# A change to a kernel

A Trainium2 kernel in raw Bass for eight cores. Each change is traced through the code before it is run; then its result is given, and at the end why.

## The inputs

The reference program's inputs, by name, type and shape, before any split over the cores:

~~~text
L0_attn_a_x: float32 [8, 2048, 1024]
L0_attn_a_Wq: float32 [1024, 1024]
L0_attn_a_Wk: float32 [1024, 1024]
L0_attn_a_Wv: float32 [1024, 1024]
L0_attn_b_norm1_w: float32 [1024]
L0_attn_b_Wq: float32 [1024, 1024]
L0_attn_b_Wk: float32 [1024, 1024]
L0_attn_b_Wv: float32 [1024, 1024]
L0_attn_b_beta_w: float32 [1024, 1]
L0_attn_b_beta_b: float32 [1]
L0_attn_b_Wo: float32 [1024, 1024]
L0_attn_b_alpha_logit: float32 [1024]
L0_attn_b_norm2_w: float32 [1024]
L0_attn_b_w_gate: float32 [1024, 2048]
L0_attn_b_w_up: float32 [1024, 2048]
L0_attn_b_w_down: float32 [2048, 1024]
L0_ffn_w_router: float32 [1024]
L0_ffn_W1: float32 [1024, 4096]
L0_ffn_b1: float32 [4096]
L0_ffn_W2: float32 [4096, 1024]
L0_ffn_b2: float32 [1024]
~~~

## The kernel

This version passes the check below. Parts that the changes do not touch are left out, as marked.

~~~python
import numpy as np
import ml_dtypes
from contextlib import ExitStack
import concourse.bass as bass
import concourse.mybir as mybir
from concourse.bass_utils import run_bass_kernel_spmd
F32 = mybir.dt.float32
BF16 = mybir.dt.bfloat16
I32 = mybir.dt.int32
AF = mybir.ActivationFunctionType
ALU = mybir.AluOpType
AX = mybir.AxisListType.X
BF = ml_dtypes.bfloat16
P = 128
B = 8
T = 2048
D = 1024
# ... lines 18 to 21 left out
NT = T // P
ND = D // P
# ... lines 24 to 37 left out
    ii = np.arange(P)[None, :]
# ... lines 39 to 58 left out
SIGNALS = [
# ... lines 60 to 69 left out
    [('a_wvdiag', 1), ('ab_asig', 1), ('ab_m_htr', 16)],
    [('a_wvmm', 1), ('ab_hem', 16), ('ab_m_hev', 16)],
    [('a_ld0', 128), ('ab_htr', 16), ('ab_m_rstd', 4)],
    [('a_ld1', 128), ('ab_hev', 16), ('ab_m_ms', 5)],
# ... lines 74 to 81 stand in the diff
    [('a_ownev', 16), ('ab_ssv', 1)],
    [('a_qmm', 16), ('ab_P0', 4)],
# ... lines 84 to 112 left out
    [('ab_uev0', 16)],
    [('ab_uev1', 16)],
# ... lines 115 to 131 stand in the diff
    [('ab_pk2', 64)],
    [('ab_pk3', 64)],
# ... lines 134 to 175 left out
    [('ab_xst1', 16)],
    [('ab_xst2', 16)],
    [('ab_xst3', 16)],
# ... lines 179 to 184 stand in the diff
    [('ld_fb1', 16)],
    [('ab_m_pow', 1)],
]
class Mem:
# ... lines 189 to 191 left out
    def sb(self, name, shape, dtype):
        return self.es.enter_context(self.nc.sbuf_tensor(name, list(shape), dtype))
    def ps(self, name, shape, dtype=F32):
        return self.es.enter_context(self.nc.psum_tensor(name, list(shape), dtype))
def build_nc():
# ... lines 197 to 199 left out
    wD = {}
    for nm, shape in [('aWq', [D, D]), ('aWk', [D, D]), ('aWv', [D, D]), ('f_router', [1, D]), ('fW1', [D, FF]), ('fb1', [P, FF // P]), ('fW2', [FF, D]), ('fb2', [1, D]), ('b_n1', [P, D // P]), ('bWq', [D, D]), ('bWk', [D, D]), ('bWv', [D, D]), ('b_betaw', [P, D // P]), ('b_betab', [1, 1]), ('bWo', [D, D]), ('b_alpha', [P, D // P]), ('b_n2', [P, D // P]), ('b_gate', [D, HID]), ('b_up', [D, HID]), ('b_down', [HID, D])]:
        wD[nm] = nc.dram_tensor(nm, shape, F32, kind='ExternalInput').ap()
    cD = {}
    for nm, arr in consts.items():
        dt = BF16 if arr.dtype == BF else F32
        cD[nm] = nc.dram_tensor('c_' + nm, list(arr.shape), dt, kind='ExternalInput').ap()
# ... lines 207 to 216 left out
def emit(b, consts, cD, wD, x_all, out, sel_dram, upd_dram, y_dram):
# ... lines 218 to 226 left out
    def sem(name):
        return handles[name]
    def at(name, count):
        return bases[name] + count
    def total(name):
        return totals[name]
# ... lines 233 to 235 left out
    x_tok = b.sb('x_tok', (P, NT * D), F32)
    cS = {}
    for nm, arr in consts.items():
        dt = BF16 if arr.dtype == BF else F32
        cS[nm] = b.sb('cs_' + nm, arr.shape, dt)
    st = {nm: b.sb('st_' + nm, (P, NT), F32) for nm in ['rstd', 'nmr', 'rstd1']}
    ag2 = b.sb('st_ag2', (P, 2 * NT), F32)
    yag = b.sb('yst_ag', (P, 256), F32)
# ... lines 244 to 262 left out
    bn12 = mv[:, 0:12 * NT]
    ab_v8, ab_rec8, ab_sq8 = (dotw[:, k * 2 * NT:(k + 1) * 2 * NT] for k in range(3))
    m_rec, m_score, m_dot, m_a1, m_a2, m_red, m_nb, m_cum = (coef[:, k * NT:(k + 1) * NT] for k in range(8))
# ... lines 266 to 285 stand in the diff
        at_.update(onehot=at_['sdg'], rowv=at_['sdg'] + 4, prm=at_['sdg'] + 5)
    MOD_SHAPE.update(onehot=((P, NT * P), BF16), rowv=((P, 16 * NT), BF16), prm=((P, 18 * NT), F32))
    mod_buf = [{nm: at_kib(f'm{inv}_{nm}', MOD_SHAPE[nm][0], MOD_SHAPE[nm][1], kib) for nm, kib in MOD_AT[inv].items()} for inv in range(2)]
    def stage_psum(name):
        es_ps = ExitStack()
# ... lines 291 to 294 left out
    def fill_rows(g, inv):
        rows = mod_buf[inv]['xn'].bitcast(F32)[:, :].rearrange('p (tt e) -> p tt e', tt=NT)
        g.memset(rows[:, :, D // 2 + 1:SELW // 2], 0.0).then_inc(sem(f'v{inv}_xpad'), 1)
# ... lines 298 to 305 left out
        ii = v.scalar_tensor_tensor(out=dot_scrs[inv][i % 2], in0=x_tok[:, tt * D:(tt + 1) * D], scalar=1.0, in1=r_bcs[inv][:, :],
                                    op0=ALU.mult, op1=ALU.mult, accum_out=m_dot[:, tt:tt + 1])
# ... lines 308 to 310 left out
    def emit_attn_a():
# ... lines 312 to 329 left out
        es_ps = ExitStack()
# ... lines 331 to 335 left out
        es_ps = ExitStack()
# ... lines 337 to 720 left out
    ab_eb = bstat[:, 16:24]
    ab_asig = bstat[:, 24:32]
# ... lines 723 to 725 left out
    ab_bb = bstat[:, 96:97]
# ... lines 727 to 729 left out
    btw16 = bt16[:, :]
    ab_nb = yag[:, 32:48]
    ab_s1 = yag[:, 48:64]
    ab_e1 = yag[:, 64:80]
    n1w = yag[:, 0:8]
    n2w = yag[:, 8:16]
    alph = yag[:, 16:24]
# ... lines 737 to 769 stand in the diff
        L = mod_buf[inv]
        xn, acc, sel_fm, sel_tok, h1q, w1, w2 = (L[k] for k in ('xn', 'acc', 'sel_fm', 'sel_tok', 'h1q', 'w1', 'w2'))
        sdg, cmp_ = L['sdg'], L['cmp']
        b2_bc = b2_bcs[inv]
# ... lines 774 to 779 stand in the diff
        meta_w = xn32[:, :].rearrange('p (tt e) -> p tt e', tt=NT)[:, :, 512]
        sel32 = sel_tok.bitcast(F32)
# ... lines 782 to 786 left out
        es_ps = ExitStack()
# ... lines 788 to 792 left out
        es_ps = ExitStack()
# ... lines 794 to 797 left out
        def mod_gpsimd(g):
# ... lines 799 to 801 left out
            for c in range(8):
                g.indirect_dma_start(out=sel32[:, c * SELW // 2:(c + 1) * SELW // 2], out_offset=None, in_=selv,
                                     in_offset=bass.IndirectOffsetOnAxis(idx_sel[:, c:c + 1], axis=0), bounds_check=bc2_reg,
                                     oob_is_err=True).then_inc(sem(V + f'gat{c}'), 16)
            if inv == 0:
                g.dma_start(out=w2[:, :].rearrange('p (k n) -> p k n', k=ND),
                            in_=wD['fW2'].rearrange('(k p) n -> p k n', p=P)[:, 0:ND, :]).then_inc(sem(V + 'ldw2'), 16)
            for q in range(1, NQ4):
# ... lines 810 to 818 stand in the diff
                    g.dma_start(out=n2w, in_=wD['b_n2']).then_inc(sem('ab_vecs'), 16)
                    g.dma_start(out=alph, in_=wD['b_alpha']).then_inc(sem('ab_vecs'), 16)
                    g.dma_start(out=btw, in_=wD['b_betaw']).then_inc(sem('ab_vecs'), 16)
                    g.dma_start(out=swv_tmp[0:1, 0:1], in_=wD['b_betab']).then_inc(sem('ab_vecs'), 16)
                if inv == 0 and q == 2:
                    g.wait_ge(sem(V + 'h2ev'), at(V + 'h2ev', 16))
                    g.dma_start(out=bwv[:, :].rearrange('p (k n) -> p k n', k=ND), in_=wD['bWv'].rearrange('(k p) n -> p k n', p=P)).then_inc(sem('ab_wv_ld'), 16)
            if inv == 0:
                g.wait_ge(sem('zrow'), at('zrow', 16))
                g.wait_ge(sem(V + 'gidx'), at(V + 'gidx', 1))
                for tt in range(NT):
                    if tt < 8:
                        g.wait_ge(sem(V + f'upd{tt % 2}'), at(V + f'upd{tt % 2}', 16 * (tt // 2 + 1)))
                        g.wait_ge(sem(V + 'xln'), at(V + 'xln', tt + 1))
                    if tt == 8:
# ... lines 834 to 840 stand in the diff
                    g.wait_ge(sem(V + 'h2ev'), at(V + 'h2ev', 48 + 2 * rt + 2))
                    g.indirect_dma_start(out=out, out_offset=bass.IndirectOffsetOnAxis(idx_sel[:, rt:rt + 1], axis=0),
                                         in_=acc[:, rt * D:(rt + 1) * D], in_offset=None, bounds_check=bc2_reg, oob_is_err=True,
                                         compute_op=ALU.add).then_inc(sem(V + 'sadd'), 16)
                g.wait_ge(sem(V + 'sadd'), at(V + 'sadd', 128))
        @blk.sync
        def mod_sync(s):
            s.wait_ge(sem(V + 'xpad'), at(V + 'xpad', 1))
            for tt in range(NT):
                s.wait_ge(sem(V + 'xn'), at(V + 'xn', tt + 1))
                s.dma_start(out=selv[tt * P:(tt + 1) * P, :],
# ... lines 852 to 858 stand in the diff
            else:
                dv = out.rearrange('(tt p) d -> p tt d', p=P)
                xv = x_tok[:, :].rearrange('p (tt d) -> p tt d', tt=NT)
# ... lines 862 to 867 left out
        def mod_vector(v):
# ... lines 869 to 875 left out
            v.reciprocal(out=m_rec[:, :], in_=m_rec[:, :]).then_inc(sem(V + 'inv'), 1)
# ... lines 877 to 898 left out
                ii.then_inc(sem(V + 'cmp'), 1)
            def rank_finish():
# ... lines 901 to 909 left out
                v.tensor_tensor_scan(out=m_cum[:, 1:NT], data0=cS['ones32'][:, 0:NT - 1], data1=m_flag[:, 0:NT - 1],
                                     initial=0.0, op0=ALU.mult, op1=ALU.add).then_inc(sem(V + 'flag'), 1)
# ... lines 912 to 953 left out
                v.wait_ge(sem(V + f'gat{c}'), at(V + f'gat{c}', 16))
            v.tensor_copy(w_sel[:, :], sel_w).then_inc(sem(V + 'meta'), 1)
# ... lines 956 to 962 stand in the diff
                    v.drain()
                if q == 0:
                    v.tensor_tensor(out=a_, in0=h2ps[m % 4][:, :], in1=b2_bc[:, h * 512:(h + 1) * 512],
                                    op=ALU.add).then_inc(sem(V + 'h2ev'), 1)
                else:
                    if q == 1 and h == 0:
# ... lines 969 to 976 stand in the diff
            s.wait_ge(sem(V + 'inv'), at(V + 'inv', 1))
            s.activation(out=st['rstd'][:, :], in_=m_rec[:, :], func=AF.Sqrt).then_inc(sem(V + 'rstd'), 1)
            s.wait_ge(sem(V + 'score'), at(V + 'score', 1))
            s.activation(out=meta_w, in_=m_score[:, :], func=AF.Sigmoid)
            s.wait_ge(sem(V + 'nmr'), at(V + 'nmr', 1))
            for tt in range(NT):
                s.activation(out=xn[:, tt * SELW:tt * SELW + D], in_=x_tok[:, tt * D:(tt + 1) * D], func=AF.Identity,
                             scale=st['rstd'][:, tt:tt + 1], bias=st['nmr'][:, tt:tt + 1]).then_inc(sem(V + 'xn'), 1)
# ... lines 985 to 988 left out
            for q, u, ft, r0, w in ((q, u, *unit) for q in range(NQ4) for u, unit in enumerate(ups[q])):
# ... lines 990 to 994 left out
                             bias=fb1_s[:, q * 8 + ft:q * 8 + ft + 1]).then_inc(sem(V + 'gelu'), 1)
                if q == 1 and u >= 8:
                    rt = u - 8
                    s.wait_ge(sem(V + 'h2ev'), at(V + 'h2ev', 2 * rt + 2))
# ... lines 999 to 1001 left out
        def mod_tensor(t):
# ... lines 1003 to 1015 left out
                t.wait_ge(sem(V + 'cmp'), at(V + 'cmp', NT - J))
# ... lines 1017 to 1022 left out
            t.matmul(pos[:, 0:NT], lhsT=cS['ones32'][:, :], rhs=m_cum[:, :], start=False, stop=True).then_inc(sem(V + 'pos'), 1)
# ... lines 1024 to 1029 left out
            def sel_transpose(c):
# ... lines 1031 to 1033 left out
                for dt in range(ND):
                    ii = t.transpose(out=selps[c % 2][:, dt * P:(dt + 1) * P], in_=sel_tok[:, c * SELW + dt * P:c * SELW + (dt + 1) * P],
                                     identity=cS['ident16'][:, :])
# ... lines 1037 to 1045 stand in the diff
                    if n >= 4:
                        t.wait_ge(sem(V + 'gelu'), at(V + 'gelu', n - 3))
                    for dt in range(ND):
                        ii = t.matmul(h1ps[n % 4][:, 0:w], lhsT=w1[:, dt * D + ft * P:dt * D + (ft + 1) * P],
                                      rhs=sel_fm[:, dt * D + r0:dt * D + r0 + w], start=dt == 0, stop=dt == ND - 1)
# ... lines 1051 to 1068 stand in the diff
    es_mtr.enter_context(nc.psum_tensor('ab_mpad', [P, T], F32))
    mtr = [es_mtr.enter_context(nc.psum_tensor(f'ab_mtr{i}', [P, D], BF16)) for i in range(2)]
    es_mtr.close()
    def m_group_sums(v, lo, hi):
        v.drain()
        for tt in range(lo, hi):
# ... lines 1075 to 1081 left out
        v.reciprocal(out=ab_ms[:, lo:hi], in_=ab_ms[:, lo:hi]).then_inc(sem('ab_m_ms'), 1)
# ... lines 1083 to 1091 left out
    def m_transpose(t, tt):
# ... lines 1093 to 1095 left out
        for dt in range(ND):
            ii = t.transpose(out=mtr[tt % 2][:, dt * P:(dt + 1) * P], in_=m_rot[tt % 2][:, dt * P:(dt + 1) * P],
                             identity=cS['ident16'][:, :])
        ii.then_inc(sem('ab_m_htr'), 1)
    def m_evict(v, tt):
        v.wait_ge(sem('ab_m_htr'), at('ab_m_htr', tt + 1))
        sb, tl = divmod(tt, 4)
        v.tensor_tensor(out=xfm16[:, sb * 4096:(sb + 1) * 4096].rearrange('p (dt t) -> p dt t', dt=ND)[:, :, tl * P:(tl + 1) * P],
                        in0=mtr[tt % 2][:, :].rearrange('p (dt t) -> p dt t', dt=ND),
                        in1=n2w.unsqueeze(2).to_broadcast([P, ND, P]), op=ALU.mult).then_inc(sem('ab_m_hev'), 1)
    def emit_attnb():
        V = 'ab_'
        NSB = 4
        SROWS = NT // 2
# ... lines 1110 to 1120 stand in the diff
        bwq = xt16[:, 8192:16384]
# ... lines 1122 to 1133 stand in the diff
        es_ps = ExitStack()
        bank0h = es_ps.enter_context(nc.psum_tensor('ab_bank0h', [P, 512], BF16))
        es_ps.close()
        dgram = bank[0:4]
        pj = bank[4:8]
# ... lines 1139 to 1143 left out
        def fm_sb(buf, sb, dt, lo=0, hi=512):
            return buf[:, sb * 4096 + dt * 512 + lo:sb * 4096 + dt * 512 + hi]
# ... lines 1146 to 1190 left out
        def attn_b_gpsimd(g):
            g.wait_ge(sem(V + 'hem'), at(V + 'hem', 4))
            g.wait_ge(sem(V + 'xst0'), at(V + 'xst0', 16))
            g.dma_start(out=bwo.rearrange('p (k n) -> p k n', k=ND), in_=wD['bWo'].rearrange('(k p) n -> p k n', p=P)).then_inc(sem(V + 'wo_ld'), 16)
            g.wait_ge(sem(V + 'hem'), at(V + 'hem', 8))
            g.wait_ge(sem(V + 'xst1'), at(V + 'xst1', 16))
            g.dma_start(out=bwq.rearrange('p (k n) -> p k n', k=ND), in_=wD['bWq'].rearrange('(k p) n -> p k n', p=P)).then_inc(sem(V + 'wq_ld'), 16)
        @blk.sync
# ... lines 1199 to 1206 stand in the diff
                s.wait_ge(sem(V + f'xst{j}'), at(V + f'xst{j}', 16))
            for i in range(NT):
# ... lines 1209 to 1213 left out
                if i >= 4:
                    s.wait_ge(sem(V + 'xl'), at(V + 'xl', i - 3))
# ... lines 1216 to 1266 stand in the diff
                                     scalar2=None, op0=ALU.mult)
            ii.then_inc(sem(V + 'wos'), 1)
# ... lines 1269 to 1281 left out
            v.wait_ge(sem(V + 'beta'), at(V + 'beta', 1))
# ... lines 1283 to 1297 left out
                                    in1=cS['ident16'][:, :].unsqueeze(1).to_broadcast([P, 4, P]), op=ALU.add).then_inc(sem(V + 'invTe'), 1)
# ... lines 1299 to 1332 left out
            def o_add(i):
                v.wait_ge(sem(V + 'xl'), at(V + 'xl', i + 1))
                v.wait_ge(sem(V + 'omm'), at(V + 'omm', i + 1))
                for h in range(2):
                    lo = i * D + h * 512
# ... lines 1338 to 1346 left out
            for i in range(NT):
# ... lines 1348 to 1369 left out
                for tt in M_TILES.get(i, ((), ()))[1]:
                    m_evict(v, tt)
            o_add(NT - 1)
            x_stats(NT - 1)
# ... lines 1374 to 1381 stand in the diff
                             scale=asc[:, tt:tt + 1], bias=bsc[:, tt:tt + 1]).then_inc(sem(V + 'hem'), 1)
            def k_evict(n):
# ... lines 1384 to 1409 stand in the diff
            for n in range(64):
                s.wait_ge(sem(V + 'pmm'), at(V + 'pmm', n + 1))
# ... lines 1412 to 1419 left out
            def g_evict(I, j):
                lo = (max(-1, j - 4 * I) + 1) * P
                n = tile_no('g', I, j)
                s.wait_ge(sem(V + 'tmm0'), at(V + 'tmm0', n + 1))
                s.activation(out=g_tile(I, j)[:, lo:512], in_=bankG[:, lo:512], func=AF.Identity).then_inc(sem(V + 'tev0'), 1)
# ... lines 1425 to 1433 left out
            for i in range(NT):
# ... lines 1435 to 1447 left out
                s.activation(out=u_tok[:, i * D + 512:(i + 1) * D], in_=w_ps(i, 1)[:, :], func=AF.Identity).then_inc(sem(V + 'uev1'), 1)
                s.wait_ge(sem(V + f'xrl{i % 4}'), at(V + f'xrl{i % 4}', 16 * (i // 4 + 1)))
                s.activation(out=x_tok[:, i * D:(i + 1) * D], in_=x_tok[:, i * D:(i + 1) * D], func=AF.Identity, scale=ab_s1[:, i:i + 1],
                             bias=ab_nb[:, i:i + 1]).then_inc(sem(V + 'xl'), 1)
# ... lines 1452 to 1457 left out
                        s_evict(I, j)
                for tt in M_TILES.get(i + 1, ((), ()))[0]:
# ... lines 1460 to 1485 stand in the diff
                    for dt in range(ND):
                        t.matmul(bank[2][:, tt:tt + 1], lhsT=fm_tile(h_fm, tt, dt), rhs=btw16[:, dt:dt + 1], start=dt == 0, stop=dt == ND - 1)
                if g == 3:
                    t.wait_ge(sem(V + 'vecs'), at(V + 'vecs', 80))
                    ii = t.matmul(bank[2][:, NT:NT + 1], lhsT=cS['ones32'][0:1, :], rhs=swv_tmp[0:1, 0:1], start=True, stop=True)
# ... lines 1491 to 1512 stand in the diff
                    for dt in range(ND):
                        ii = t.matmul(dgram[g][:, q * P:(q + 1) * P], lhsT=fm_tile(k_fm, k, dt), rhs=fm_tile(k_fm, k, dt),
                                      start=dt == 0, stop=dt == ND - 1)
# ... lines 1516 to 1521 stand in the diff
                    tt, h = divmod(n, 2)
                    for dt in range(ND):
                        ii = t.matmul(pj[n % 4][:, :], lhsT=v_fm[:, dt * T + tt * P:dt * T + (tt + 1) * P],
# ... lines 1525 to 1565 left out
            def kq_tile(kind, I, j):
# ... lines 1567 to 1569 left out
                lo = (jj + 1) * P if kind == 'g' else max(0, jj) * P
# ... lines 1571 to 1580 left out
                    ii = t.transpose(out=mtr[0][:, dt * P:(dt + 1) * P], in_=fm_tile(k_fm, j, dt), identity=cS['ident16'][:, :])
# ... lines 1582 to 1681 left out
    def emit_mlp():
        V = 'ab_'
# ... lines 1684 to 1705 left out
                        v.wait_ge(sem(V + 'm_umm'), at(V + 'm_umm', fi + 1))
# ... lines 1707 to 1709 left out
                        ii.then_inc(sem(V + 'm_pev'), 1)
# ... lines 1711 to 1715 left out
                            v.wait_ge(sem(V + 'm_dmm'), at(V + 'm_dmm', 8 * gidx + 2 * ttl + nh + 1))
# ... lines 1717 to 1731 left out
        def mlp_scalar(s):
# ... lines 1733 to 1746 left out
            s.wait_ge(sem(V + 'm_pev'), at(V + 'm_pev', total(V + 'm_pev')))
            for tt in range(NT - 4, NT - 1):
                xt, mean, var = x_tok[:, tt * D:(tt + 1) * D], ag2[:, 2 * tt:2 * tt + 1], ag2[:, 2 * tt + 1:2 * tt + 2]
# ... lines 1750 to 1779 left out
                            t.wait_ge(sem(V + 'm_pev'), at(V + 'm_pev', fi - 1))
                        for dt in range(ND):
                            ii = t.matmul(psA[2 + ft % 2][:, 0:512], lhsT=wu_buf[:, dt * D + ft * P:dt * D + (ft + 1) * P], rhs=xfm16[:, tb * 4096 + dt * 512:tb * 4096 + (dt + 1) * 512], start=dt == 0, stop=dt == ND - 1)
                        ii.then_inc(sem(V + 'm_umm'), 1)
# ... lines 1784 to 1795 left out
                                    t.wait_ge(sem(V + 'm_pev'), at(V + 'm_pev', gidx * ND + ff + 1))
                                ii = t.matmul(dst, lhsT=prod_t[:, ff * 512 + ttl * P:ff * 512 + (ttl + 1) * P], rhs=wd_buf[:, ff * D + nh * 512:ff * D + (nh + 1) * 512], start=ff == 0, stop=ff == ND - 1)
                            ii.then_inc(sem(V + 'm_dmm'), 1)
        @blk.gpsimd
        def mlp_gpsimd(g):
# ... lines 1801 to 1816 left out
            g.dma_start(out=mod_buf[1]['w1'][:, :].rearrange('p (k n) -> p k n', k=ND),
                        in_=wD['fW1'].rearrange('(k p) n -> p k n', p=P)[:, :, 0:D]).then_inc(sem('v1_ldw1'), 16)
            g.dma_start(out=mod_buf[1]['w2'][:, :].rearrange('p (k n) -> p k n', k=ND),
                        in_=wD['fW2'].rearrange('(k p) n -> p k n', p=P)[:, 0:ND, :]).then_inc(sem('v1_ldw2'), 16)
            for tt in range(NT):
                if tt == NT - 4:
                    g.wait_ge(sem(V + 'm_gmm'), at(V + 'm_gmm', 8 * NTB))
                    load_gate(1)
                    g.wait_ge(sem(V + 'm_umm'), at(V + 'm_umm', 8 * NTB))
                    load_up(1)
                if tt == NT - 1:
                    g.wait_ge(sem(V + 'm_dmm'), at(V + 'm_dmm', 8 * NTB))
                    load_down(1)
                g.wait_ge(sem(V + 'm_xadd'), at(V + 'm_xadd', 2 * (tt + 1)))
                if tt >= 4:
# ... lines 1832 to 1840 stand in the diff
    emit_mod(1)
_CACHE = {}
# ... lines 1843 to 1859 left out
~~~

## The check

Each version is built for the chip and then run in the instruction-level simulator with its race detector on. The run must end, and the outputs must be finite and agree with the reference within bounds. A version can fail by a data race, a semaphore race, a deadlock, NaN or inf, wrong values, a read of memory that it has not written, or a refusal by the build. The simulator fills memory that was never written with NaN and refuses most reads of bytes that still belong to an earlier tile.

## Change 1, to the kernel above

~~~diff
--- before.py
+++ after.py
@@ -74,8 +74,9 @@
     [('a_ld2', 128), ('ab_bmm', 1), ('ab_m_gmm', 64)],
     [('a_ld3', 128), ('ab_bbv', 1), ('ab_m_umm', 64)],
     [('a_ld4', 128), ('ab_beta', 1), ('ab_m_pev', 64)],
-    [('a_ld5', 128), ('ab_vmm', 8)],
-    [('a_ld6', 128), ('ab_vscan', 8)],
+    [('a_ld5', 128), ('ab_vmm', 32)],
+    [('a_ld6', 128), ('ab_vscan', 32)],
+    [('ab_vcast', 32)],
     [('a_ld7', 128), ('ab_kmm', 32)],
     [('a_ownln', 16), ('ab_kev', 32)],
     [('a_owntr', 16), ('ab_dgmm', 4)],
@@ -115,17 +116,22 @@
     [('ab_omm', 16)],
     [('ab_oev', 16)],
     [('ab_xl', 16)],
-    [('ab_xin0', 32)],
-    [('ab_xin1', 32)],
-    [('ab_xin2', 32)],
-    [('ab_xin3', 32)],
+    [('ab_xt0', 16)],
+    [('ab_xt1', 16)],
+    [('ab_xt2', 16)],
+    [('ab_xt3', 16)],
+    [('ab_xt4', 16)],
+    [('ab_xt5', 16)],
+    [('ab_xt6', 16)],
+    [('ab_xt7', 16)],
     [('ab_xin4', 32)],
     [('ab_xin5', 32)],
     [('ab_xin6', 32)],
     [('ab_xin7', 32)],
-    [('ab_rec', 4)],
-    [('ab_sq', 4)],
-    [('ab_asc', 4)],
+    [('ab_rec', 5)],
+    [('ab_sq', 5)],
+    [('ab_asc', 5)],
+    [('ab_btw', 1)],
     [('ab_wd1', 16)],
     [('ab_pk0', 64)],
     [('ab_pk1', 64)],
@@ -179,6 +185,7 @@
     [('zrow', 16)],
     [('v0_ldw1', 64), ('v1_ldw1', 64)],
     [('v0_ldw2', 64), ('v1_ldw2', 64)],
+    [('v0_ldw2b', 16)],
     [('v0_ldr', 16), ('v1_ldr', 16)],
     [('v0_ldb2', 16), ('v1_ldb2', 16)],
     [('ld_c', 240)],
@@ -266,20 +273,21 @@
     arena = (nc.sbuf_base + 31) // 32 * 32
     def at_kib(name, shape, dtype, kib):
         return nc.alloc_sbuf_tensor_at(name, list(shape), dtype, offset=arena + int(kib * 1024))
-    xfm16 = at_kib('xln_fm', (P, ND * T), BF16, 34)
-    wg_buf = at_kib('wg_buf', (P, ND * D), BF16, 66)
-    xb16 = at_kib('gate_prod', (P, 8192), BF16, 82)
+    xfm16 = at_kib('xln_fm', (P, ND * T), BF16, 66)
+    wg_buf = at_kib('wg_buf', (P, ND * D), BF16, 34)
+    xb16 = at_kib('gate_prod', (P, 8192), BF16, 50)
+    h_fm = at_kib('h_fm', (P, ND * T), BF16, 34)
     wu_buf = at_kib('wu_buf', (P, ND * D), BF16, 98)
     wd_buf = at_kib('wd_buf', (P, ND * D), BF16, 0)
     dot_scr = at_kib('dot_scr', (P, 2 * D), BF16, 116)
     m_rot = [at_kib('m_rot0', (P, D), BF16, 32), at_kib('m_rot1', (P, D), BF16, 134.25)]
     dot_scrs = [[dot_scr[:, 0:D], dot_scr[:, D:2 * D]], [m_rot[0][:, :], m_rot[1][:, :]]]
     r_bcs = [at_kib('r_bc', (P, D), F32, 120), at_kib('r_bc1', (P, D), F32, 130.25)]
-    b2_bcs = [at_kib('b2_bc', (P, D), F32, 124), at_kib('b2_bc1', (P, D), F32, 84)]
+    b2_bcs = [at_kib('b2_bc', (P, D), F32, 124), at_kib('b2_bc1', (P, D), F32, 52)]
     bwk = at_kib('bwk', (P, ND * D), BF16, 100)
     bwv = at_kib('bwv', (P, ND * D), BF16, 116)
     MOD_AT = [dict(xn=0, acc=0, sel_fm=34, w1=50, sel_tok=100, h1q=66, w2=84, sdg=100, cmp=108),
-              dict(xn=34, acc=34, sel_fm=0, w1=16, sel_tok=97.5, h1q=66.25, w2=114, sdg=98, cmp=106)]
+              dict(xn=65, acc=65, sel_fm=0, w1=16, sel_tok=97.5, h1q=34, w2=114, sdg=98, cmp=106)]
     MOD_SHAPE = dict(xn=((P, NT * SELW), BF16), acc=((P, 8 * D), F32), sel_fm=((P, ND * D), BF16), w1=((P, ND * D), BF16),
                      sel_tok=((P, 8 * SELW), BF16), h1q=((P, 8 * D), BF16), w2=((P, ND * D), BF16), sdg=((P, T), F32), cmp=((P, 2 * T), BF16))
     for at_ in MOD_AT:
@@ -737,33 +745,57 @@
     btw = yag[:, 24:32]
     asc = yag[:, 80:96]
     bsc = yag[:, 96:112]
-    def norm_stats(v, j):
-        v.wait_ge(sem(f'ab_xin{j}'), at(f'ab_xin{j}', 32))
-        for tt in (2 * j, 2 * j + 1):
-            v.bn_stats(bn12[:, 12 * tt:12 * tt + 6], x_tok[:, tt * D:tt * D + 512])
-            v.bn_stats(bn12[:, 12 * tt + 6:12 * tt + 12], x_tok[:, tt * D + 512:(tt + 1) * D])
+    NORM_GROUPS = [(0, 4), (4, 6), (6, 8), (8, 12), (12, 16)]
+    def xin(tt):
+        return f'ab_xt{tt}' if tt < 8 else f'ab_xin{tt // 2}'
+    def norm_stats(v, tt):
+        v.wait_ge(sem(xin(tt)), at(xin(tt), total(xin(tt))))
+        v.bn_stats(bn12[:, 12 * tt:12 * tt + 6], x_tok[:, tt * D:tt * D + 512])
+        v.bn_stats(bn12[:, 12 * tt + 6:12 * tt + 12], x_tok[:, tt * D + 512:(tt + 1) * D])
     def norm_group_roots(v, g):
+        lo, hi = NORM_GROUPS[g]
+        n = hi - lo
         v.drain()
-        for tt in range(4 * g, 4 * g + 4):
+        for tt in range(lo, hi):
             v.bn_aggr(ag2[:, 2 * tt:2 * tt + 2], bn12[:, 12 * tt:12 * tt + 12])
         v.drain()
-        var4 = ag2[:, 8 * g + 1:8 * g + 8:2]
-        v.tensor_scalar(out=ab_v8[:, 8 * g:8 * g + 4], in0=var4, scalar1=1e-05, scalar2=None, op0=ALU.add)
-        v.tensor_scalar(out=ab_v8[:, 8 * g + 4:8 * g + 8], in0=var4, scalar1=1.0 + 1e-06, scalar2=1e-11, op0=ALU.mult, op1=ALU.add)
+        var = ag2[:, 2 * lo + 1:2 * hi:2]
+        v.tensor_scalar(out=ab_v8[:, 2 * lo:2 * lo + n], in0=var, scalar1=1e-05, scalar2=None, op0=ALU.add)
+        v.tensor_scalar(out=ab_v8[:, 2 * lo + n:2 * hi], in0=var, scalar1=1.0 + 1e-06, scalar2=1e-11, op0=ALU.mult, op1=ALU.add)
         v.drain()
-        v.reciprocal(out=ab_rec8[:, 8 * g:8 * g + 8], in_=ab_v8[:, 8 * g:8 * g + 8]).then_inc(sem('ab_rec'), 1)
+        v.reciprocal(out=ab_rec8[:, 2 * lo:2 * hi], in_=ab_v8[:, 2 * lo:2 * hi]).then_inc(sem('ab_rec'), 1)
     def norm_sqrt(s, g):
+        lo, hi = NORM_GROUPS[g]
         s.wait_ge(sem('ab_rec'), at('ab_rec', g + 1))
-        s.activation(out=ab_sq8[:, 8 * g:8 * g + 8], in_=ab_rec8[:, 8 * g:8 * g + 8], func=AF.Sqrt).then_inc(sem('ab_sq'), 1)
+        s.activation(out=ab_sq8[:, 2 * lo:2 * hi], in_=ab_rec8[:, 2 * lo:2 * hi], func=AF.Sqrt).then_inc(sem('ab_sq'), 1)
     def norm_scales(v, g):
+        lo, hi = NORM_GROUPS[g]
+        n = hi - lo
         v.wait_ge(sem('ab_sq'), at('ab_sq', g + 1))
-        mean4 = ag2[:, 8 * g:8 * g + 8:2]
-        v.tensor_copy(ab_s1[:, 4 * g:4 * g + 4], ab_sq8[:, 8 * g:8 * g + 4])
-        v.scalar_tensor_tensor(out=ab_nb[:, 4 * g:4 * g + 4], in0=mean4, scalar=-1.0, in1=ab_sq8[:, 8 * g:8 * g + 4],
+        mean = ag2[:, 2 * lo:2 * hi:2]
+        v.tensor_copy(asc[:, lo:hi], ab_sq8[:, 2 * lo + n:2 * hi])
+        v.scalar_tensor_tensor(out=bsc[:, lo:hi], in0=mean, scalar=-1.0, in1=ab_sq8[:, 2 * lo + n:2 * hi],
+                               op0=ALU.mult, op1=ALU.mult).then_inc(sem('ab_asc'), 1)
+        v.tensor_copy(ab_s1[:, lo:hi], ab_sq8[:, 2 * lo:2 * lo + n])
+        v.scalar_tensor_tensor(out=ab_nb[:, lo:hi], in0=mean, scalar=-1.0, in1=ab_sq8[:, 2 * lo:2 * lo + n],
                                op0=ALU.mult, op1=ALU.mult)
-        v.tensor_copy(asc[:, 4 * g:4 * g + 4], ab_sq8[:, 8 * g + 4:8 * g + 8])
-        v.scalar_tensor_tensor(out=bsc[:, 4 * g:4 * g + 4], in0=mean4, scalar=-1.0, in1=ab_sq8[:, 8 * g + 4:8 * g + 8],
-                               op0=ALU.mult, op1=ALU.mult).then_inc(sem('ab_asc'), 1)
+    es_htr = ExitStack()
+    htr = [es_htr.enter_context(nc.psum_tensor(f'ab_ht{i}', [P, D], BF16)) for i in range(2)]
+    es_htr.close()
+    def h_transpose(t, tt):
+        t.wait_ge(sem('ab_hem'), at('ab_hem', tt + 1))
+        if tt >= 2:
+            t.wait_ge(sem('ab_hev'), at('ab_hev', tt - 1))
+        for dt in range(ND):
+            ii = t.transpose(out=htr[tt % 2][:, dt * P:(dt + 1) * P], in_=m_rot[tt % 2][:, dt * P:(dt + 1) * P],
+                             identity=cS['ident16'][:, :])
+        ii.then_inc(sem('ab_htr'), 1)
+    def h_evict(v, tt):
+        v.wait_ge(sem('ab_htr'), at('ab_htr', tt + 1))
+        sb, tl = divmod(tt, 4)
+        v.tensor_tensor(out=h_fm[:, sb * 4096:(sb + 1) * 4096].rearrange('p (dt t) -> p dt t', dt=ND)[:, :, tl * P:(tl + 1) * P],
+                        in0=htr[tt % 2][:, :].rearrange('p (dt t) -> p dt t', dt=ND),
+                        in1=n1w.unsqueeze(2).to_broadcast([P, ND, P]), op=ALU.mult).then_inc(sem('ab_hev'), 1)
     def emit_mod(inv):
         V = f'v{inv}_'
         NQ4 = FF // D
@@ -774,6 +806,11 @@
         ups = [[(ft, a * 256, 256) for a in range(2) for ft in range(8)] + [(ft, 512, 512) for ft in range(8)]]
         ups += [[(ft, h * 512, 512) for h in range(2) for ft in range(8)] for q in range(1, NQ4)]
         up0 = [0, 24, 40, 56]
+        downs = [[(rt, h) for rt in range(8) for h in range(2)] for q in range(NQ4)]
+        if inv == 0:
+            downs[2] = [(rt, h) for h in range(2) for rt in range(8)]
+            downs[3] = [(rt, h) for h in range(2) for rt in range(4)] + [(rt, h) for rt in range(4, 8) for h in range(2)]
+        row_done = [48 + max(u for u, (rt, h) in enumerate(downs[3]) if rt == r) + 1 for r in range(8)]
         mean_f = -32.0 if inv == 0 else -1.0
         selv = sel_dram.ap()
         xn32 = xn.bitcast(F32)
@@ -810,9 +847,15 @@
                 g.wait_ge(sem(V + 'h1mm'), at(V + 'h1mm', up0[q]))
                 g.dma_start(out=w1[:, :].rearrange('p (k n) -> p k n', k=ND),
                             in_=wD['fW1'].rearrange('(k p) n -> p k n', p=P)[:, :, q * D:(q + 1) * D]).then_inc(sem(V + 'ldw1'), 16)
-                g.wait_ge(sem(V + 'h2mm'), at(V + 'h2mm', 16 * q))
-                g.dma_start(out=w2[:, :].rearrange('p (k n) -> p k n', k=ND),
-                            in_=wD['fW2'].rearrange('(k p) n -> p k n', p=P)[:, q * ND:(q + 1) * ND, :]).then_inc(sem(V + 'ldw2'), 16)
+                if inv == 0 and q == 3:
+                    for h in range(2):
+                        g.wait_ge(sem(V + 'h2mm'), at(V + 'h2mm', 40 + 8 * h))
+                        g.dma_start(out=w2[:, :].rearrange('p (k n) -> p k n', k=ND)[:, :, h * 512:(h + 1) * 512],
+                                    in_=wD['fW2'].rearrange('(k p) n -> p k n', p=P)[:, q * ND:(q + 1) * ND, h * 512:(h + 1) * 512]).then_inc(sem((V + 'ldw2', V + 'ldw2b')[h]), 16)
+                else:
+                    g.wait_ge(sem(V + 'h2mm'), at(V + 'h2mm', 16 * q))
+                    g.dma_start(out=w2[:, :].rearrange('p (k n) -> p k n', k=ND),
+                                in_=wD['fW2'].rearrange('(k p) n -> p k n', p=P)[:, q * ND:(q + 1) * ND, :]).then_inc(sem(V + 'ldw2'), 16)
                 if inv == 0 and q == 1:
                     g.dma_start(out=bwk[:, :].rearrange('p (k n) -> p k n', k=ND), in_=wD['bWk'].rearrange('(k p) n -> p k n', p=P)).then_inc(sem('ab_wk_ld'), 16)
                     g.dma_start(out=n1w, in_=wD['b_n1']).then_inc(sem('ab_vecs'), 16)
@@ -834,7 +877,7 @@
                         g.wait_ge(sem(V + 'xln'), at(V + 'xln', NT))
                     g.indirect_dma_start(out=x_tok[:, tt * D:(tt + 1) * D], out_offset=None, in_=upd_dram.ap()[0:1 + P * min(tt + 1, 8), :],
                                          in_offset=bass.IndirectOffsetOnAxis(idx_add[:, tt:tt + 1], axis=0), bounds_check=bcz_reg,
-                                         oob_is_err=True, compute_op=ALU.add).then_inc(sem(f'ab_xin{tt // 2}'), 16)
+                                         oob_is_err=True, compute_op=ALU.add).then_inc(sem(xin(tt)), 16)
             else:
                 g.wait_ge(sem(V + 'xst'), at(V + 'xst', 64))
                 for rt in range(8):
@@ -852,7 +895,7 @@
                             in_=xn32[:, tt * SELW // 2:(tt + 1) * SELW // 2]).then_inc(sem(V + f'xnst{tt // 4}'), 16)
             if inv == 0:
                 for rt in range(8):
-                    s.wait_ge(sem(V + 'h2ev'), at(V + 'h2ev', 48 + 2 * rt + 2))
+                    s.wait_ge(sem(V + 'h2ev'), at(V + 'h2ev', row_done[rt]))
                     if rt >= 2:
                         s.wait_ge(sem(V + f'upd{rt % 2}'), at(V + f'upd{rt % 2}', 16 * (rt // 2)))
                     s.dma_start(out=upd_dram.ap()[1 + rt * P:1 + (rt + 1) * P, :], in_=acc[:, rt * D:(rt + 1) * D]).then_inc(sem(V + f'upd{rt % 2}'), 16)
@@ -956,7 +999,7 @@
             v.wait_ge(sem(V + 'ldb2'), at(V + 'ldb2', 16))
             for m in range(64):
                 q, u = divmod(m, 16)
-                rt, h = divmod(u, 2)
+                rt, h = downs[q][u]
                 v.wait_ge(sem(V + 'h2mm'), at(V + 'h2mm', m + 1))
                 a_ = acc[:, rt * D + h * 512:rt * D + (h + 1) * 512]
                 if u == 0:
@@ -969,8 +1012,19 @@
                         v.wait_ge(sem(V + 'scl'), at(V + 'scl', rt + 1))
                     v.scalar_tensor_tensor(out=a_, in0=h2ps[m % 4][:, :], scalar=w_sel[:, rt:rt + 1], in1=a_,
                                            op0=ALU.mult, op1=ALU.add).then_inc(sem(V + 'h2ev'), 1)
-                if inv == 0 and m == 61:
-                    norm_stats(v, 0)
+                if inv == 0 and m >= 55:
+                    if m < 59:
+                        norm_stats(v, m - 55)
+                    if m == 58:
+                        norm_group_roots(v, 0)
+                    if m == 59:
+                        norm_scales(v, 0)
+                    if m == 61:
+                        v.wait_ge(sem('ab_vecs'), at('ab_vecs', 80))
+                    if m >= 61:
+                        h_evict(v, m - 61)
+            if inv == 0:
+                h_evict(v, 3)
         @blk.scalar
         def mod_scalar(s):
             s.activation(out=st['rstd1'][:, 0:1], in_=cS['eps_ln'][:, :], func=AF.Sqrt)
@@ -1037,9 +1091,9 @@
                 ii.then_inc(sem(V + 'selt'), 1)
             for c in range(2):
                 sel_transpose(c)
-            for q in range(NQ4):
-                t.wait_ge(sem(V + 'ldw1'), at(V + 'ldw1', 16 * (q + 1)))
-                for u, (ft, r0, w) in enumerate(ups[q]):
+            def up_units(q, us):
+                for u in us:
+                    ft, r0, w = ups[q][u]
                     n = up0[q] + u
                     if q == 0 and ft == 0:
                         t.wait_ge(sem(V + 'selev'), at(V + 'selev', (r0 + w) // P))
@@ -1051,18 +1105,41 @@
                     ii.then_inc(sem(V + 'h1mm'), 1)
                     if q == 0 and u in (1, 3, 5, 7, 9, 11):
                         sel_transpose(2 + u // 2)
-                t.wait_ge(sem(V + 'ldw2'), at(V + 'ldw2', 16 * (q + 1)))
-                for u in range(16):
+            def down_units(q, us):
+                last = up0[q + 1] if q + 1 < NQ4 else 72
+                for u in us:
                     m = 16 * q + u
-                    rt, h = divmod(u, 2)
-                    if u % 8 == 0:
-                        t.wait_ge(sem(V + 'gelu'), at(V + 'gelu', up0[q + 1] - 8 + u if q + 1 < NQ4 else 64 + u))
+                    rt, h = downs[q][u]
+                    if rt % 4 == 0 and h == 0:
+                        t.wait_ge(sem(V + 'gelu'), at(V + 'gelu', last - 8 + 2 * rt - (inv == 0)))
                     if m >= 4:
                         t.wait_ge(sem(V + 'h2ev'), at(V + 'h2ev', m - 3))
                     for ff in range(8):
+                        if inv == 0 and rt % 4 == 0 and h == 0 and ff == 7:
+                            t.wait_ge(sem(V + 'gelu'), at(V + 'gelu', last - 8 + 2 * rt))
                         ii = t.matmul(h2ps[m % 4][:, :], lhsT=h1q[:, ff * D + rt * P:ff * D + (rt + 1) * P],
                                       rhs=w2[:, ff * D + h * 512:ff * D + (h + 1) * 512], start=ff == 0, stop=ff == 7)
                     ii.then_inc(sem(V + 'h2mm'), 1)
+            for q in range(NQ4):
+                t.wait_ge(sem(V + 'ldw1'), at(V + 'ldw1', 16 * (q + 1)))
+                if inv == 0 and q == 3:
+                    up_units(q, range(0, 8))
+                    t.wait_ge(sem(V + 'ldw2'), at(V + 'ldw2', 64))
+                    down_units(q, range(0, 4))
+                    t.wait_ge(sem(V + 'ldw2b'), at(V + 'ldw2b', 16))
+                    down_units(q, range(4, 8))
+                    up_units(q, range(8, 16))
+                    down_units(q, range(8, 14))
+                    h_transpose(t, 0)
+                    down_units(q, range(14, 15))
+                    h_transpose(t, 1)
+                    down_units(q, range(15, 16))
+                    h_transpose(t, 2)
+                    h_transpose(t, 3)
+                else:
+                    up_units(q, range(len(ups[q])))
+                    t.wait_ge(sem(V + 'ldw2'), at(V + 'ldw2', 16 * (q + 1)))
+                    down_units(q, range(16))
     emit_attn_a()
     emit_mod(0)
     es_mtr = ExitStack()
@@ -1110,11 +1187,12 @@
         v_fm = at_kib('v_fm', (P, ND * T), BF16, 0)
         q_fm = at_kib('q_fm', (P, ND * T), BF16, 0)
         u_tok = at_kib('u_tok', (P, NT * D), BF16, 98)
-        h_fm = at_kib('h_fm', (P, ND * T), BF16, 66)
         gq3 = at_kib('gq3', (P, 15 * 512), BF16, 0)
-        k_tok = at_kib('k_tok', (P, 8 * D), BF16, 66)
-        s_st = at_kib('s_st', (P, ND * D), BF16, 82)
-        k_fm = at_kib('k_fm', (P, ND * T), BF16, 34)
+        k_tok = at_kib('k_tok', (P, 8 * D), BF16, 34)
+        s_st = at_kib('s_st', (P, ND * D), BF16, 50)
+        k_fm = at_kib('k_fm', (P, ND * T), BF16, 66)
+        v_scr = [at_kib('v_scr0', (P, 512), F32, 98), at_kib('v_scr1', (P, 512), F32, 132)]
+        v_last = yag[:, 144:152]
         inv_mt = at_kib('inv_mt', (P, NT * P), BF16, 130)
         xt16 = x_tok.bitcast(BF16)
         bwo = xt16[:, 0:8192]
@@ -1122,12 +1200,6 @@
         inv_pt = xt16[:, 14 * 2048:14 * 2048 + 512]
         inv_p = xt16[:, 15 * 2048:16 * 2048]
         ab_ssm = ab_ss[:, 16:32]
-        es_ps = ExitStack()
-        big = [es_ps.enter_context(nc.psum_tensor(f'ab_big{i}', [P, T], F32)) for i in range(2)]
-        es_ps.close()
-        es_ps = ExitStack()
-        htr = [es_ps.enter_context(nc.psum_tensor(f'ab_ht{i}', [P, D], BF16)) for i in range(2)]
-        es_ps.close()
         es_ps = ExitStack()
         bank = [es_ps.enter_context(nc.psum_tensor(f'ab_bank{i}', [P, 512], F32)) for i in range(8)]
         es_ps.close()
@@ -1199,8 +1271,8 @@
         def attn_b_sync(s):
             xv_ = x_tok[:, :].rearrange('p (tt d) -> p tt d', tt=NT)
             yv_ = y_dram.ap().rearrange('(tt p) d -> p tt d', p=P)
-            for k in range(8):
-                s.wait_ge(sem(V + f'xin{k}'), at(V + f'xin{k}', 32))
+            for tt in (0, 1, 2, 3, 4, 5, 6, 7, 9, 11, 13, 15):
+                s.wait_ge(sem(xin(tt)), at(xin(tt), total(xin(tt))))
             for j in range(4):
                 s.dma_start(out=yv_[:, 4 * j:4 * j + 4, :], in_=xv_[:, 4 * j:4 * j + 4, :]).then_inc(sem(V + f'xst{j}'), 16)
             for j in range(4):
@@ -1216,51 +1288,45 @@
                 s.dma_start(out=x_tok[:, i * D:(i + 1) * D], in_=y_dram[i * P:(i + 1) * P, :]).then_inc(sem(V + f'xrl{i % 4}'), 16)
         @blk.vector
         def attn_b_vector(v):
-            def h_evict(tt):
-                v.wait_ge(sem(V + 'htr'), at(V + 'htr', tt + 1))
-                sb, tl = divmod(tt, 4)
-                v.tensor_tensor(out=h_fm[:, sb * 4096:(sb + 1) * 4096].rearrange('p (dt t) -> p dt t', dt=ND)[:, :, tl * P:(tl + 1) * P],
-                                in0=htr[tt % 2][:, :].rearrange('p (dt t) -> p dt t', dt=ND),
-                                in1=n1w.unsqueeze(2).to_broadcast([P, ND, P]), op=ALU.mult).then_inc(sem(V + 'hev'), 1)
-            v.wait_ge(sem(V + 'vecs'), at(V + 'vecs', 80))
-            v.tensor_copy(btw16, btw)
-            norm_stats(v, 1)
-            norm_group_roots(v, 0)
-            norm_scales(v, 0)
-            h_evict(0)
-            h_evict(1)
-            h_evict(2)
-            h_evict(3)
-            norm_stats(v, 2)
-            norm_stats(v, 3)
+            def v_scan(g, c):
+                n = ND * g + c
+                v.wait_ge(sem(V + 'vmm'), at(V + 'vmm', n + 1))
+                if n >= 2:
+                    v.wait_ge(sem(V + 'vcast'), at(V + 'vcast', n - 1))
+                scr = v_scr[n % 2]
+                v.tensor_tensor_scan(out=scr[:, :], data0=ab_eb[:, c:c + 1].to_broadcast([P, 512]), data1=pj[n % 4][:, :],
+                                     initial=0.0 if g == 0 else v_last[:, c:c + 1], op0=ALU.mult, op1=ALU.add).then_inc(sem(V + 'vscan'), 1)
+                v.drain()
+                v.tensor_copy(v_last[:, c:c + 1], scr[:, 511:512])
+            for tt in (4, 5):
+                norm_stats(v, tt)
             norm_group_roots(v, 1)
             norm_scales(v, 1)
-            norm_stats(v, 4)
-            h_evict(4)
-            h_evict(5)
-            norm_stats(v, 5)
-            norm_group_roots(v, 2)
-            h_evict(6)
-            norm_scales(v, 2)
-            h_evict(7)
-            norm_stats(v, 6)
-            norm_stats(v, 7)
-            norm_group_roots(v, 3)
-            for tt in (8, 9, 10):
-                h_evict(tt)
-            norm_scales(v, 3)
-            h_evict(11)
-            for tt in range(12, NT):
-                h_evict(tt)
             v.wait_ge(sem(V + 'asig'), at(V + 'asig', 1))
             v.tensor_scalar(out=ab_eb[:, :], in0=ab_asig[:, :], scalar1=-1.0, scalar2=1.0, op0=ALU.mult, op1=ALU.add)
-            v.drain()
-            v.wait_ge(sem(V + 'bmm'), at(V + 'bmm', 1))
-            v.tensor_copy(ab_bb[:, 0:1], bank[2][:, NT:NT + 1]).then_inc(sem(V + 'bbv'), 1)
+            for tt in (6, 7):
+                norm_stats(v, tt)
+            norm_group_roots(v, 2)
+            norm_scales(v, 2)
+            h_evict(v, 4)
+            h_evict(v, 5)
             for c in range(ND):
-                v.wait_ge(sem(V + 'vmm'), at(V + 'vmm', c + 1))
-                v.tensor_tensor_scan(out=v_fm[:, c * T:(c + 1) * T], data0=ab_eb[:, c:c + 1].to_broadcast([P, T]), data1=big[c % 2][:, :],
-                                     initial=0.0, op0=ALU.mult, op1=ALU.add).then_inc(sem(V + 'vscan'), 1)
+                v_scan(0, c)
+                if c in (2, 3):
+                    h_evict(v, c + 4)
+            for g in range(1, NSB):
+                if g < NSB - 1:
+                    for tt in range(4 * g + 4, 4 * g + 8):
+                        norm_stats(v, tt)
+                    norm_group_roots(v, g + 2)
+                    norm_scales(v, g + 2)
+                else:
+                    v.wait_ge(sem(V + 'bmm'), at(V + 'bmm', 1))
+                    v.tensor_copy(ab_bb[:, 0:1], bank[2][:, NT:NT + 1]).then_inc(sem(V + 'bbv'), 1)
+                for c in range(ND):
+                    v_scan(g, c)
+                    if g < NSB - 1 and c < 4:
+                        h_evict(v, 4 * g + 4 + c)
             v.wait_ge(sem(V + 'wo_ld'), at(V + 'wo_ld', 16))
             for dt in range(ND):
                 ii = v.tensor_scalar(out=bwo[:, dt * D:(dt + 1) * D], in0=bwo[:, dt * D:(dt + 1) * D], scalar1=ab_asig[:, dt:dt + 1],
@@ -1374,8 +1440,9 @@
         @blk.scalar
         def attn_b_scalar(s):
             def h_tile(tt):
-                if tt % 4 == 0:
-                    s.wait_ge(sem(V + 'asc'), at(V + 'asc', tt // 4 + 1))
+                for g, (lo, hi) in enumerate(NORM_GROUPS):
+                    if tt == lo:
+                        s.wait_ge(sem(V + 'asc'), at(V + 'asc', g + 1))
                 if tt >= 2:
                     s.wait_ge(sem(V + 'htr'), at(V + 'htr', tt - 1))
                 s.activation(out=m_rot[tt % 2][:, :], in_=x_tok[:, tt * D:(tt + 1) * D], func=AF.Identity,
@@ -1384,26 +1451,31 @@
                 sb, c = divmod(n, ND)
                 s.wait_ge(sem(V + 'kmm'), at(V + 'kmm', n + 1))
                 s.activation(out=fm_sb(k_fm, sb, c), in_=pj[n % 4][:, :], func=AF.Identity).then_inc(sem(V + 'kev'), 1)
+            def v_cast(n):
+                g, c = divmod(n, ND)
+                s.wait_ge(sem(V + 'vscan'), at(V + 'vscan', n + 1))
+                s.activation(out=v_fm[:, c * T + g * 512:c * T + (g + 1) * 512], in_=v_scr[n % 2][:, :],
+                             func=AF.Identity).then_inc(sem(V + 'vcast'), 1)
             norm_sqrt(s, 0)
             for tt in range(4):
                 h_tile(tt)
-            norm_sqrt(s, 1)
-            h_tile(4)
-            h_tile(5)
+            s.wait_ge(sem(V + 'vecs'), at(V + 'vecs', 80))
+            s.activation(out=btw16, in_=btw, func=AF.Identity).then_inc(sem(V + 'btw'), 1)
+            s.activation(out=ab_asig[:, :], in_=alph, func=AF.Sigmoid).then_inc(sem(V + 'asig'), 1)
+            root_at = {5: 1, 8: 2, 13: 3, 21: 4}
+            tile_at = {5: (4, 5), 7: (6, 7), 12: (8,), 13: (9,), 14: (10,), 15: (11,), 20: (12,), 21: (13,), 22: (14,), 23: (15,)}
             for g in range(4):
                 for u in range(8):
-                    if g + 2 < 4 and u == 5:
-                        norm_sqrt(s, g + 2)
                     k_evict(8 * g + u)
+                    if 8 * g + u + 1 in root_at:
+                        norm_sqrt(s, root_at[8 * g + u + 1])
+                    for tt in tile_at.get(8 * g + u, ()):
+                        h_tile(tt)
                     if g == 3 and u == 1:
-                        s.wait_ge(sem(V + 'vecs'), at(V + 'vecs', 80))
-                        s.activation(out=ab_asig[:, :], in_=alph, func=AF.Sigmoid).then_inc(sem(V + 'asig'), 1)
                         s.wait_ge(sem(V + 'bbv'), at(V + 'bbv', 1))
                         s.activation(out=ab_beta[:, :], in_=bank[2][:, 0:NT], func=AF.Sigmoid, bias=ab_bb[:, 0:1]).then_inc(sem(V + 'beta'), 1)
-                    if g + 1 < 4 and u in (1, 3):
-                        h_tile(4 * g + 6 + u // 2)
-                    if g + 2 < 4 and u in (6, 7):
-                        h_tile(4 * g + 8 + u - 6)
+                for c in range(ND):
+                    v_cast(ND * g + c)
             s.wait_ge(sem(V + 'ssv'), at(V + 'ssv', 1))
             s.activation(out=ab_kn, in_=ab_ssm, func=AF.Sqrt)
             s.drain()
@@ -1460,26 +1532,31 @@
                     m_normalize(s, tt)
         @blk.tensor
         def attn_b_tensor(t):
-            def h_transpose(tt):
-                t.wait_ge(sem(V + 'hem'), at(V + 'hem', tt + 1))
-                if tt >= 2:
-                    t.wait_ge(sem(V + 'hev'), at(V + 'hev', tt - 1))
-                for dt in range(ND):
-                    ii = t.transpose(out=htr[tt % 2][:, dt * P:(dt + 1) * P], in_=m_rot[tt % 2][:, dt * P:(dt + 1) * P],
-                                     identity=cS['ident16'][:, :])
-                ii.then_inc(sem(V + 'htr'), 1)
             def k_unit(n):
                 sb, c = divmod(n, ND)
-                if n >= 4:
+                if c >= 4:
                     t.wait_ge(sem(V + 'kev'), at(V + 'kev', n - 3))
+                elif sb >= 1:
+                    t.wait_ge(sem(V + 'vscan'), at(V + 'vscan', n - 3))
                 for dt in range(ND):
                     ii = t.matmul(pj[n % 4][:, :], lhsT=bwk[:, dt * D + c * P:dt * D + (c + 1) * P], rhs=fm_sb(h_fm, sb, dt),
                                   start=dt == 0, stop=dt == ND - 1)
                 ii.then_inc(sem(V + 'kmm'), 1)
+            def v_unit(n):
+                sb, c = divmod(n, ND)
+                if c >= 4:
+                    t.wait_ge(sem(V + 'vscan'), at(V + 'vscan', n - 3))
+                else:
+                    t.wait_ge(sem(V + 'kev'), at(V + 'kev', ND * sb + c + 5))
+                for dt in range(ND):
+                    ii = t.matmul(pj[n % 4][:, :], lhsT=bwv[:, dt * D + c * P:dt * D + (c + 1) * P], rhs=fm_sb(h_fm, sb, dt),
+                                  start=dt == 0, stop=dt == ND - 1)
+                ii.then_inc(sem(V + 'vmm'), 1)
+            turn_at = {6: 4, 7: 5}
+            turn_v = {3: 6, 4: 7, 8: 8, 9: 9, 10: 10, 11: 11, 16: 12, 17: 13, 18: 14, 19: 15}
             t.wait_ge(sem('v0_h2ev'), at('v0_h2ev', 64))
-            for tt in range(4):
-                h_transpose(tt)
             t.wait_ge(sem(V + 'wk_ld'), at(V + 'wk_ld', 16))
+            t.wait_ge(sem(V + 'btw'), at(V + 'btw', 1))
             for g in range(4):
                 t.wait_ge(sem(V + 'hev'), at(V + 'hev', 4 * g + 4))
                 for tt in range(4 * g, 4 * g + 4):
@@ -1491,22 +1568,15 @@
                     ii.then_inc(sem(V + 'bmm'), 1)
                 for u in range(8):
                     k_unit(8 * g + u)
-                    if g + 1 < 4 and u in (1, 2, 4, 6):
-                        h_transpose(4 * g + 4 + (1, 2, 4, 6).index(u))
-            t.wait_ge(sem(V + 'wv_ld'), at(V + 'wv_ld', 16))
-            for c in range(ND):
-                if c == 0:
-                    t.wait_ge(sem(V + 'beta'), at(V + 'beta', 1))
-                elif c == 1:
-                    t.wait_ge(sem(V + 'kev'), at(V + 'kev', 32))
-                else:
-                    t.wait_ge(sem(V + 'vscan'), at(V + 'vscan', c - 1))
-                for sb in range(NSB):
-                    for dt in range(ND):
-                        ii = t.matmul(big[c % 2][:, sb * 512:(sb + 1) * 512], lhsT=bwv[:, dt * D + c * P:dt * D + (c + 1) * P],
-                                      rhs=fm_sb(h_fm, sb, dt), start=dt == 0, stop=dt == ND - 1)
-                ii.then_inc(sem(V + 'vmm'), 1)
-            t.wait_ge(sem(V + 'vscan'), at(V + 'vscan', ND - 1))
+                    if 8 * g + u in turn_at:
+                        h_transpose(t, turn_at[8 * g + u])
+                if g == 0:
+                    t.wait_ge(sem(V + 'wv_ld'), at(V + 'wv_ld', 16))
+                for c in range(ND):
+                    v_unit(8 * g + c)
+                    if 8 * g + c in turn_v:
+                        h_transpose(t, turn_v[8 * g + c])
+            t.wait_ge(sem(V + 'beta'), at(V + 'beta', 1))
             for g in range(4):
                 for q in range(4):
                     k = 4 * g + q
@@ -1516,6 +1586,8 @@
                 ii.then_inc(sem(V + 'dgmm'), 1)
             t.wait_ge(sem(V + 'wos'), at(V + 'wos', 1))
             def proj_unit(n):
+                if n == 0:
+                    t.wait_ge(sem(V + 'vcast'), at(V + 'vcast', 4 * ND))
                 if n >= 4:
                     t.wait_ge(sem(V + 'pev'), at(V + 'pev', n - 3))
                 if n < 32:
@@ -1832,9 +1904,8 @@
                     g.wait_ge(sem(V + f'pk{tt % 4}'), at(V + f'pk{tt % 4}', 16 * (tt // 4)))
                 g.dma_start(out=x_tok[:, tt * D:(tt + 1) * D], in_=y_dram[tt * P:(tt + 1) * P, :],
                             accum_op=ALU.add).then_inc(sem(V + f'pk{tt % 4}'), 16)
-            g.wait_ge(sem(V + 'm_umm'), at(V + 'm_umm', total(V + 'm_umm')))
+            g.wait_ge(sem(V + 'm_dmm'), at(V + 'm_dmm', total(V + 'm_dmm')))
             fill_rows(g, 1)
-            g.wait_ge(sem(V + 'm_pev'), at(V + 'm_pev', total(V + 'm_pev')))
             g.dma_start(out=b2_bcs[1][:, :], in_=wD['fb2'][0, :].partition_broadcast(P)).then_inc(sem('v1_ldb2'), 16)
     emit_attnb()
     emit_mlp()
~~~

### Trace

1. The hunks, in order.
- SIGNALS: `ab_vmm` and `ab_vscan` go 8→32; `ab_vcast`, `ab_xt0..7`, `ab_btw`, `v0_ldw2b` are new; `ab_rec/sq/asc` go 4→5.
- Arena: `xfm16`/`k_fm` swap with `wg_buf`/`xb16`/`h_fm`/`k_tok`/`s_st` (34↔66 KiB); mod 1 `xn`/`acc` move to 65, `h1q` to 34, `b2_bc1` to 52.
- Norm helpers: five groups. `htr` and the h helpers are hoisted before `emit_mod`.
- Mod: `downs` order, `row_done`, a split q=3 `w2` load, per-tile `xt` semaphores, norm and h work inside mod 0.
- attn_b: V projected per 512 tokens through `pj`, scanned into `v_scr`, cast by ScalarE into `v_fm`. `big` is gone.
- MLP tail: `fill_rows` waits `m_dmm`.

2. Semaphore totals. `v0_ldw2` gets q=0,1,2 and the first half of q=3: 4×16 = 64. `v0_ldw2b` gets 16. `xin(tt)` gives 16 each for tt<8 and 32 per pair above. `sync` waits tiles 0..7, 9, 11, 13, 15 with `total(xin(tt))`, so every tile is covered. The closing lines are the SIGNALS rows.

3. Does the half load of `w2` overwrite weights in use? `downs[2]` runs h=0 first, m=32..39, then h=1, m=40..47. `40 + 8 * h` is 40, then 48, so each half is finished. q=3 units 0..3 have h=0 (wait `ldw2` 64); units 4..7 have h=1 (wait `ldw2b` 16). Units 8..15 follow both. Closed.

4. `h1q`: units 56..63 produce tokens 0..511. Row 0 waits gelu 63 and, before ff=7, gelu 64; row 4 waits 71, then 72. Only ft=7 can be missing at the lower count. Could gelu 56 overwrite `h1q` while the reordered `downs[2]` still reads it? Its `h1mm` 57 comes from a matmul behind m=47, and the Trainium skill's TensorE page states that matmuls complete in program order. The second half of the up units writes rows 512..1023, while units 0..7 read rows 0..511. Closed.

5. `row_done`: rows 0..3 finish at u=4..7, giving 53, 54, 55, 56; rows 4..7 give 58, 60, 62, 64. Each stored row has both halves.

6. Can the tail of mod 0 deadlock? Vector m=55 waits `ab_xt0`, needing h2ev 53, already given. At m=58 `xt3` needs 56. PE m=59 needs h2ev 56. At m=59 Vector waits `ab_sq` 1: ScalarE reaches `norm_sqrt(s, 0)` after gelu 72, whose up units precede m=56 on PE. PE m=61 needs h2ev 58, then `h_transpose(t, 0)` needs hem 1. Vector m=61 evicts tile 0; m=62 needs h2ev 59. Transpose 2 needs hev 1 and hem 3, and h_tile 2 needs htr 1. Transpose 3 needs hev 2. All are met in turn. `vecs` 80 is five loads issued at q=1.

7. Memory in that tail. `h_fm` 34..42 KiB lies over `sel_fm` 34..50, whose last reader is an up unit ahead of the transposes on PE. `m_rot[0]` 32..34 lies over the last 1 KiB of `xn`, whose stores fed the gathers used long before. `acc` 0..32 is not touched by h.

8. PSUM. `htr` is opened outside any open stack, so banks 0 and 1 on the layout that `bank` implies. Could m=60..63, still unevicted, sit there? The mod 0 bank assignment of `h1ps` and `h2ps` is in left-out lines, so no fault is established. If `h1ps` holds banks 0..3, gelu 72, awaited at m=56, closes it. If `h2ps` does, transpose 0 would meet m=60. This remains a risk.

9. attn_b, first group. `pj[n % 4]` is used by k 0..7, then v 0..7. v_unit(0) waits kev 5, the k 4 that used bank `pj[0]`; v_unit(3) waits kev 8; v_unit(4) waits vscan 1. k_unit(8) waits vscan 5, the v 4 scan in `pj[0]`; k_unit(12) waits kev 9. k_unit(24) waits vscan 21. v_unit(27) waits kev 32, which also covers the Gram matmuls. Closed.

10. Cross waits in group 0. Scalar runs `norm_sqrt` 1 after k_evict 4; Vector waits sq 2 and PE needs nothing from Vector until then. Transpose 4 after k_unit 6 needs hem 5, given after k_evict 5. `norm_sqrt` 2 follows k_evict 7; k_unit 7 needs only kev 4. Transpose 5 needs hev 4, from mod 0. Tiles 6 and 7 need htr 5 and 6. Transpose 6 needs hev 5 and transpose 7 hev 6, both evicted before scan 0. Scan 2 waits vcast 1, given after Scalar's tiles. Closed.

11. Middle group g=1. Tile 10 on Scalar waits htr 9: transpose 8 follows v_unit 8, needing kev 13, already given. Transpose 10 needs hev 9: Vector evicts tile 8 after scan 8, which needs vmm 9 and vcast 7. Tile 11 needs htr 10. Scan 10 needs vcast 9, coming after tile 11. Transpose 11 needs hev 10 (tile 9). No cycle. g=2 shifts by eight. In g=3, Vector waits bmm 1, issued before k_unit 24; Scalar's `bbv` follows; cast 23 precedes it.

12. `v_scr` and `v_last`. Scan n waits vcast n−1, so the cast of n−2 is done. `v_last` is copied after `v.drain()`; its next read is eight scans later with drains between, which answers the Vector page's warning about stale scalar operands. Its first read is at g=1, after the write at g=0. The recurrence continues by `initial=v_last`, and bf16 rounding happens only in the cast, so the values match one long scan. The scan has one PSUM input and fp32 SBUF output, legal for VectorE.

13. `v_scr0` 98..100 is the tail of mod 0 `w2`, finished. `v_scr1` 132..134 clears `m_rot1` at 134.25 and `bwv` ending at 132; it aliases `inv_mt`, whose first writer is partly left out. `v_fm` lies on `acc`: a cast follows a scan, which follows Vector's wait on `xt7`, behind the last `upd` store. Closed.

14. `dgram` bank 2 waits `beta`; banks 0 and 1 follow hev 16. `proj_unit(0)` waits vcast 32, hence vscan 32, so `pj` is free and `v_fm` whole. `ab_s1` and `ab_nb` are now written after the `asc` increment, but their reader uses them in the output loop, behind scans and drains. `btw16` is now written by Scalar, and PE waits `btw` 1.

15. Mod 1 layout. The new `xn` is 33 KiB, so 65+33 = 98, which overlaps `sel_tok` at 97.5 by 0.5 KiB; the gathers into `sel_tok` wait for the stores of `xn`. It covers the last 1 KiB of `xb16` and `xfm16`. `fill_rows` now waits total `m_dmm`, so product reads are done, and the up and gate products consumed before them too. `b2_bc1` 52..56 lies in `xb16`, behind the same wait, and misses `h1q` 34..50. The dropped `m_pev` wait is implied, since each down product waits for its `m_pev`.

16. Weighing. No printed line gives a failure. The riskiest new access is `htr` written while mod 0 still evicts `h2ps`; gelu 72 closes it only if those banks belonged to `h1ps`. Second is `inv_mt` over `v_scr1`. Value, deadlock and reuse checks closed. The forecast is a pass, with a bank or data race as the remaining risk.

Verdict before the run: it passes the check (chance of passing: 73 in 100).

### Result

The version passed the check. It also gave the right result on a Trainium2 chip.

## Why change 1 passed

A near version failed with a semaphore race:

~~~text
SemaphoreRace: PE (I-5398) waits for semaphore $227 v0_ldw2 >= 64, which can be met by Pool (I-3461) (incremented it to 64) and also by Pool (I-3463) (incremented it to 80): on hardware the wait may pass after either.
~~~

From that version to this one:

~~~diff
--- before.py
+++ after.py
@@ -185,5 +185,6 @@
     [('zrow', 16)],
     [('v0_ldw1', 64), ('v1_ldw1', 64)],
-    [('v0_ldw2', 80), ('v1_ldw2', 64)],
+    [('v0_ldw2', 64), ('v1_ldw2', 64)],
+    [('v0_ldw2b', 16)],
     [('v0_ldr', 16), ('v1_ldr', 16)],
     [('v0_ldb2', 16), ('v1_ldb2', 16)],
@@ -851,5 +852,5 @@
                         g.wait_ge(sem(V + 'h2mm'), at(V + 'h2mm', 40 + 8 * h))
                         g.dma_start(out=w2[:, :].rearrange('p (k n) -> p k n', k=ND)[:, :, h * 512:(h + 1) * 512],
-                                    in_=wD['fW2'].rearrange('(k p) n -> p k n', p=P)[:, q * ND:(q + 1) * ND, h * 512:(h + 1) * 512]).then_inc(sem(V + 'ldw2'), 16)
+                                    in_=wD['fW2'].rearrange('(k p) n -> p k n', p=P)[:, q * ND:(q + 1) * ND, h * 512:(h + 1) * 512]).then_inc(sem((V + 'ldw2', V + 'ldw2b')[h]), 16)
                 else:
                     g.wait_ge(sem(V + 'h2mm'), at(V + 'h2mm', 16 * q))
@@ -1126,5 +1127,5 @@
                     t.wait_ge(sem(V + 'ldw2'), at(V + 'ldw2', 64))
                     down_units(q, range(0, 4))
-                    t.wait_ge(sem(V + 'ldw2'), at(V + 'ldw2', 80))
+                    t.wait_ge(sem(V + 'ldw2b'), at(V + 'ldw2b', 16))
                     down_units(q, range(4, 8))
                     up_units(q, range(8, 16))
~~~

The riskiest new access is PE reading half 0 of the q=3 `w2` load while half 1 may be in flight. Pool issues half 1 once `h2mm` reaches 48. PE posts that at m=47, before `t.wait_ge(sem(V + 'ldw2'), at(V + 'ldw2', 64))`. The second DMA is therefore not ordered behind that wait, and nothing makes it wait for the first to land.

In the near version both halves raised `v0_ldw2`, and PE waited for 64, then 80. The message names that wait (PE I-5398), met by Pool I-3461 (to 64) or by Pool I-3463 (to 80). The deciding rule is in the message and on the Trainium skill's DMA page: a DMA's 16 counts come from engines that finish independently, so a later DMA sharing the semaphore can fill an earlier one's count before its data has landed. PE could then multiply by incomplete half-0 columns. That harm on a chip is inferred; the near version was not run on a chip.

Here `sem((V + 'ldw2', V + 'ldw2b')[h])` leaves only half 0 to take `ldw2` from 48 to 64, and half 1 has its own wait for 16. Whole loads can share `ldw2`: Pool issues the next only after `h2mm` 16·q, which PE reaches behind the previous load's wait. The kernel before the change had only such loads.

The trace in hindsight. The forecast was right. Steps 2 and 3 decided the `w2` split: totals of 64 and 16, overwrites gated at `h2mm` 40 and 48, and units 4..7 behind `ldw2b`. They stop short of the main reason: neither asks what a shared semaphore would do while both halves are in flight, so the real risk is covered only by its counts. Step 8 rested on the left-out bank assignment of `h1ps` and `h2ps`, and step 13 on the partly left-out first write of `inv_mt`. The simulator's pass reports no conflict at either place; the chip result was right too, without showing which banks are used.

To carry over. When one load is split into DMAs whose parts are waited for separately, and a later one is issued neither after the consumer's wait for the first nor after the first has landed, check that each part has its own semaphore. Correct totals do not suffice, since a later DMA's counts can meet an earlier part's wait.
